# A change to a kernel

A Trainium2 kernel in raw Bass for eight cores. Each change is traced through the code before it is run; then its result is given, and at the end why.

## The inputs

From the reference program:

~~~python
kernel_name = 'mk_conv_seq_d4_conv_nhwc256_r4_e3513c'
~~~

The reference program's inputs, by name, type and shape, before any split over the cores:

~~~text
x: float32 [8, 56, 56, 64]
L0_conv_w_theta: float32 [64, 32]
L0_conv_b_theta: float32 [32]
L0_conv_w_phi: float32 [64, 32]
L0_conv_b_phi: float32 [32]
L0_conv_w_g: float32 [64, 32]
L0_conv_b_g: float32 [32]
L0_conv_w_out: float32 [32, 64]
L0_conv_b_out: float32 [64]
L1_conv_Wq: float32 [64, 64]
L1_conv_Wk: float32 [64, 64]
L1_conv_Wv1: float32 [64, 64]
L1_conv_Wv2: float32 [64, 64]
L1_conv_Wo: float32 [64, 64]
L1_conv_W1: float32 [64, 128]
L1_conv_b1: float32 [128]
L1_conv_W2: float32 [128, 64]
L1_conv_b2: float32 [64]
L1_conv_g_agg: float32 [64]
L1_conv_be_agg: float32 [64]
L1_conv_g_out: float32 [64]
L1_conv_be_out: float32 [64]
L2_conv_wqkv1: float32 [384, 64]
L2_conv_a1: float32 [1, 16]
L2_conv_g1: float32 [64]
L2_conv_b1: float32 [64]
L2_conv_wqkv2: float32 [384, 64]
L2_conv_a2: float32 [1, 16]
L2_conv_g2: float32 [64]
L2_conv_b2: float32 [64]
L2_conv_wqkv3: float32 [384, 64]
L2_conv_a3: float32 [1, 16]
L2_conv_g3: float32 [64]
L2_conv_b3: float32 [64]
L2_conv_wqkv4: float32 [384, 64]
L2_conv_a4: float32 [1, 16]
L2_conv_g4: float32 [64]
L2_conv_b4: float32 [64]
L2_conv_proj_w: float32 [64, 320]
L2_conv_proj_b: float32 [64]
L2_conv_gp: float32 [64]
L2_conv_bp: float32 [64]
L2_conv_edge_skel: int32 [2, 49]
L2_conv_edge_cay: int32 [2, 120]
L3_conv_w1: float32 [2, 8, 8, 8]
L3_conv_b1: float32 [2, 8, 8]
L3_conv_w2: float32 [2, 8, 8, 8]
L3_conv_b2: float32 [2, 8, 8]
~~~

## The kernel

This version passes the check below. Parts that the changes do not touch are left out, as marked.

~~~python
from contextlib import ExitStack
import numpy as np
import concourse.bass as bass
from concourse import mybir
F32 = mybir.dt.float32
BF16 = mybir.dt.bfloat16
ALU = mybir.AluOpType
ACT = mybir.ActivationFunctionType
AX = mybir.AxisListType
CORES = 8
B, H, W, C = 1, 56, 56, 64
N = H * W
P = 128
def on_chip(nc, ctx, signals, stage):
# ... lines 15 to 18 left out
    return buffer, semaphore, ctx.enter_context(nc.psum_tensor(f"{stage}_banks", [P, 8, 512], F32))
def shifted(ap, offset, dims):
    return bass.AP(ap.tensor, ap.offset + offset, [list(ap.ap[0])] + [list(d) for d in dims])
def wait_for(engine, signal, value):
    if value > 0:
        engine.wait_ge(signal, value)
X_FIRST = 8
X_PARTS = (2, 4)
def load_rows(queue, dst, x, first, rest):
    ROW, NT = 64, H // 2
    pixel = lambda u, t, rows, tiles: bass.AP(x.tensor, x.offset + (2 * t + u) * W * C, [[C, rows], [2 * W * C, tiles], [1, C]])
# ... lines 30 to 35 left out
def nonlocal_stage(nc, signals, x, w_both, w_g, w_out, identity, ident, tokens, later):
    D = w_both.shape[2]
    TT = 2 * W
    NT = N // TT
    ROW = 64
    NQ = 8 * W
    QC = N // NQ
    PER = NQ // TT
    KT = [P] * (N // P) + [N % P]
    NK = len(KT)
# ... lines 46 to 57 left out
    early = [("T", 0), ("T", 1), ("P", (THETA, 0)), ("P", (PHI, 0))]
    AHEAD = 2
    for c in range(1, QC):
        early += [("T", c + 1)] * (c + 1 < QC) + [("P", (PHI, c))] + [("A", (0, c - 1, t)) for t in range(PER)]
# ... lines 62 to 70 left out
    for c in range(QC):
        first = c * PAIRS
        if c + 1 < QC:
            beside[first + PAIRS - 2].append(("R", c + 1))
        if c + 2 < QC:
            beside[first + 2].append(("P", (THETA, c + 2)))
        beside[first + PAIRS].append(("Z", c))
        beside[min(first + PAIRS + 3, UNITS)].append(("Y", c))
    JOBS = early + [job for jobs in beside for job in jobs]
    AT = {job: n for n, job in enumerate(JOBS)}
    OWNER = {"T": "act", "P": "act", "G": "act", "A": "dve", "R": "act", "Z": "act", "Y": "dve"}
# ... lines 82 to 92 left out
    with ExitStack() as ctx:
# ... lines 94 to 102 left out
        part, nmax, left = sb("part", [TT, PER, QC]), sb("nmax", [TT, PER]), sb("left", [TT, 2, PER])
# ... lines 104 to 127 left out
        def _(pe):
# ... lines 129 to 133 left out
            def side_job(n):
# ... lines 135 to 138 left out
                if what == "T" and m == 0:
                    pe.wait_ge(ident_in, 16)
                    pe.wait_ge(x_first, 16 * X_PARTS[0])
                if what == "T" and m == X_FIRST // PER:
                    pe.wait_ge(x_rest, 16 * X_PARTS[1])
                if what == "T":
                    for k in range(PER):
                        mm = pe.transpose(bank[0:C, k * P:(k + 1) * P], x_in[:, m * PER + k, :], ident[:, :])
                if what == "P":
# ... lines 148 to 151 left out
                    pe.wait_ge(act_out, emptied(AT["T", c])[1])
                    mm = pe.matmul(bank[:, 0:NQ], w8[:, 4 * which:4 * which + 4, :].rearrange("p i d -> p (i d)"), xT[:, c * NQ:(c + 1) * NQ], start=True, stop=True)
                if what == "G":
                    tiles = G_PARTS[m]
                    pe.wait_ge(wg_in, 16)
                    pe.wait_ge(act_out, emptied(AT["T", min(2 * m + 1, QC - 1)])[1])
# ... lines 158 to 171 left out
                if what == "Y":
                    pe.wait_ge(y_ready, m + 1)
                    pe.wait_ge(act_out, emptied(AT["Z", m])[1])
# ... lines 175 to 177 left out
                if what == "Z":
# ... lines 179 to 181 left out
                    for k, (rows, tile) in enumerate(summed):
                        r = 32 * (k % 4)
                        mm = pe.matmul(bank[r:r + D, 0:NQ], ones[0:rows, :], tile, start=(k < 4), stop=(k + 4 >= len(summed)))
# ... lines 185 to 236 left out
            at = len(early)
            for n in range(UNITS + 1):
                jobs = list(range(at, at + len(beside[n])))
                at += len(jobs)
# ... lines 241 to 253 left out
        def _(act):
            act.dma_start(ident[:, :], identity).then_inc(ident_in, 16)
# ... lines 256 to 259 left out
            def side_job(n):
# ... lines 261 to 264 left out
                if what == "T":
                    act.activation(xT[0:C, m * NQ:(m + 1) * NQ].rearrange("p (r w) -> p r w", w=W),
                                   bank[0:C, :].rearrange("p (r w) -> p r w", w=ROW)[:, :, 0:W], ACT.Copy).then_inc(act_out, 1)
                if what == "P":
                    which, c = m
                    act.activation(projected[which][:, c * NQ:(c + 1) * NQ], bank[:, 0:NQ], ACT.Copy).then_inc(act_out, 1)
                if what == "R":
                    act.activation(less[:, m * NQ:(m + 1) * NQ], bank[0:LESS, 0:NQ], ACT.Copy).then_inc(act_out, 1)
                if what == "Z":
                    if m >= 2:
                        act.wait_ge(side_mm, AT["Y", m - 2] + 1)
                    act.activation(ysum[:, m % 2, :, 0:W], bank[:, 0:NQ].rearrange("p (r w) -> p r w", w=W), ACT.Copy).then_inc(act_out, 1)
                if what == "G":
                    full = [t for t in G_PARTS[m] if KT[t] == P]
                    ins = act.activation(g[:, full[0]:full[-1] + 1, :], bank[:, 0:len(full) * D].rearrange("p (m a) -> p m a", a=D), ACT.Copy)
                    if G_PARTS[m][-1] == NK - 1:
                        ins = act.activation(g[0:KT[-1], NK - 1, :], bank[0:KT[-1], len(full) * D:(len(full) + 1) * D], ACT.Copy)
                    ins.then_inc(act_out, 1)
            for n in range(len(early)):
                side_job(n)
            at = len(early)
            for n in range(UNITS + 1):
                if n < UNITS:
                    c, u = n // PAIRS, n % PAIRS
                    for m in pair(u):
                        i = tile_of(c, m)
                        act.wait_ge(score_mm, i + 1)
                        if i >= PROBS:
# ... lines 293 to 296 left out
                            else:
                                act.wait_ge(side_mm, AT["Z", cb] + 1)
                        act.activation(probs[0:KT[m], i % PROBS, :], ps[0:KT[m], S_BANKS[i % 4], 0:NQ], ACT.Exp).then_inc(probs_ready, 1)
                if n:
                    for _ in beside[n - 1]:
                        side_job(at)
                        at += 1
            for _ in beside[UNITS]:
                side_job(at)
                at += 1
        @block.vector
        def _(dve):
# ... lines 309 to 316 left out
            dve.tensor_copy(ident_b[:, :], ident[:, :]).then_inc(ident_b_made, 1)
            def side_job(n):
                what, m = JOBS[n]
                if what == "A":
                    c, kc, t = m
                    dve.wait_ge(side_mm, n + 1)
                    dve.tensor_reduce(part[:, t, kc:kc + 1], ps[0:TT, BANK[n], 0:NQ], AX.X, ALU.max).then_inc(dve_out, 1)
# ... lines 324 to 328 left out
            def maxima(c):
                STEPS = 5
                dve.tensor_reduce(nmax[:, :], part[:, :, :], AX.X, ALU.max, negate=True).then_inc(nmax_step, 1)
                rest = nmax[:, :]
                for n in range(PIECES):
                    dve.wait_ge(nmax_step, c * STEPS + 2 * n + 1)
                    ins = dve.tensor_copy(nmax_cols[:, :, :, n], rest.unsqueeze(2).broadcast_to([TT, PER, 2]))
                    if n == PIECES - 1:
                        ins.then_inc(nmax_ready, 1)
                        break
                    ins.then_inc(nmax_step, 1)
# ... lines 340 to 356 left out
            at = len(early)
            for n in range(UNITS + 1):
# ... lines 359 to 362 left out
                for _ in beside[n]:
                    side_job(at)
                    at += 1
        @block.gpsimd
        def _(pool):
# ... lines 368 to 370 left out
            for c in range(QC):
                to = added[:, c % 2, :]
                for m in range(1, ADDED):
                    pool.wait_ge(probs_ready, tile_of(c, m) + 1)
                    if m == 1 and c >= 2:
                        pool.wait_ge(side_mm, AT["Z", c - 2] + 1)
# ... lines 377 to 380 left out
                    pool.tensor_tensor(to, probs[:, tile_of(c, 0) % PROBS, :] if m == 1 else to, probs[:, tile_of(c, m) % PROBS, :], ALU.add).then_inc(adds_done, 1)
def triangle_stage(nc, signals, tokens, turned_or_nodes, k):
    HEADS, DK = 8, 8
    HH = HEADS // 2
    ROW = 64
    TT = 2 * ROW
    NT = H // 2
    CH = 8 * W
    NC = N // CH
    JP = 64
    PAD = JP * W
    GR = 4
    IIS = H // GR
    UI = 8
    NU = H // UI
# ... lines 396 to 402 left out
    FI = (8, IIS - 8)
# ... lines 404 to 407 left out
    DP = DK // 2
    DH = DK // 2
    PITCH = 2 * DK
    TL = 4
# ... lines 412 to 416 left out
    GROUPS = H // 4
# ... lines 418 to 420 left out
    GT = T2 // 2
# ... lines 422 to 424 left out
    ident, smask, wk, wq, wv, wo, w1, w2, b1c, rows, ones, evenodd = (k[n] for n in (
        "ident", "smask", "wk", "wq", "wv", "wo", "w1", "w2", "b1c", "rows", "ones", "evenodd"))
    with ExitStack() as ctx:
# ... lines 428 to 431 left out
        S = sb("S", [P, HH, JP, W])
# ... lines 433 to 435 left out
        E = area[:, 0:2 * TURNED].rearrange("p (b i l) -> p b i l", b=2, l=W)
        V1S = H * DP * PITCH
# ... lines 438 to 440 left out
        v1p, v2s = sb("v1p", [P, H, HH * DK]), sb("v2s", [P, HH, DK, W])
# ... lines 442 to 447 left out
        out_by = [ps[:, OUT_BANK + 2 * f:OUT_BANK + 2 * f + 2, 0:FI[f] * W].rearrange("p b (e x) -> p b e x", e=2) for f in range(2)]
        slot = lambda p: HH - 1 - p
        A = [S[:, slot(p), 0:IIS, :].rearrange("p j l -> p (j l)") for p in range(HH)]
# ... lines 451 to 453 left out
        yT = area[:, 0:H * ROW]
# ... lines 455 to 472 left out
        PREP = [("T", c) for c in range(NC)]
        for c in range(NC):
            PREP += [("K", c), ("Q", c)] + [("V", c // 2 - 1)] * (c % 2 == 0 and c > 0)
        FIRST_V = len(PREP)
        PREP += [("V", c) for c in range(3, NC)]
        BESIDE = {("max", 4): 3, ("max", 9): 4, ("exp", 4): 5, ("exp", 9): 6}
        PREP_BANK = [(V_BANKS + S_BANKS)[n % 8] if n < FIRST_V else V_BANKS[(n - FIRST_V) % 4] for n in range(len(PREP))]
        PREP_BY = {"T": lambda c: "act", "K": lambda c: K_BY[c], "Q": lambda c: "act" if K_BY[c] == "dve" else "dve", "V": lambda c: "act"}
# ... lines 481 to 516 left out
        def _(pe):
# ... lines 518 to 521 left out
            def prepare(n):
# ... lines 523 to 527 left out
                if what == "T":
                    for m in range(4):
                        mm = pe.transpose(pt[0:C, m * P:(m + 1) * P], x_t[:, 4 * c + m, :], ident[:, :])
                if what in "KQ":
                    if what == "K":
                        emptied(PREP_AT["T", c])
# ... lines 534 to 537 left out
                if what == "V":
# ... lines 539 to 558 left out
            for t in range(GROUPS):
# ... lines 560 to 562 left out
                if ("max", t) in BESIDE:
                    prepare(PREP_AT["V", BESIDE["max", t]])
            for t in range(GROUPS):
# ... lines 566 to 570 left out
                if ("exp", t) in BESIDE:
                    prepare(PREP_AT["V", BESIDE["exp", t]])
            def transposes(p, tls):
# ... lines 574 to 576 left out
                for tl in tls:
# ... lines 578 to 580 left out
                    for m in range(TL):
                        mm = pe.transpose(ps[0:JP, t_bank(p, tl), m * P:(m + 1) * P], shifted(S[:, slot(p), 0, :], TL * tl + m, [[W, JP]]), ident[:, :])
# ... lines 583 to 594 left out
            for p in range(HH):
# ... lines 596 to 598 left out
                for u in range(UNITS):
# ... lines 600 to 607 left out
                    for r in range(2):
                        bank, n, per = out_at(2 * ub + r)
                        for dp in range(DH // 2):
                            for g in range(GR):
                                d2 = dh * (DH // 2) + dp
                                at = DK + p % 2 * V1S + ((GR * (2 * ub + r) + g) * DP + d2) * PITCH - 2 * d2
                                mm = pe.matmul(ps[32 * g:32 * g + 2 * DK, bank, 0:2 * per * W].rearrange("p (e x) -> p e x", e=2)[:, :, n * W:(n + 1) * W],
                                               v1s_[:, at:at + 2 * DK], products[:, GR * r + g, 2 * dp:2 * dp + 2, :], start=(n == 0 and d2 == 0), stop=(n == per - 1 and d2 == DP - 1))
# ... lines 616 to 628 left out
            for n in range(4):
                if n % 2 == 0:
                    pe.wait_ge(wo_out, n + 2)
                for t in range(GT * n, GT * n + GT):
                    mm = pe.transpose(ps[0:TT, 2 + n, (t - GT * n) * C:(t - GT * n + 1) * C], yT[0:C, t * TT:(t + 1) * TT], ident[0:C, 0:C])
                mm.then_inc(y_mm, 1)
            def turn_h(c):
# ... lines 636 to 639 left out
                for t in range(*FT[c]):
                    m = t - FT[c][0]
                    mm = pe.transpose(ps[0:C, c % 2, m * TT:(m + 1) * TT], h1[:, t, :], ident[:, :])
# ... lines 643 to 661 left out
        def scaled_copy(engine, e, dst, src, scale):
            return engine.activation(dst, src, ACT.Copy, scale=scale) if e == "act" else engine.tensor_scalar(dst, src, scale, None, ALU.mult)
        def plain_copy(engine, e, dst, src):
            return engine.activation(dst, src, ACT.Copy) if e == "act" else engine.tensor_copy(dst, src)
        def keys_queries(engine, e, values_out=None):
            for n, (what, c) in enumerate(PREP[:FIRST_V]):
                pt, cols = ps[:, PREP_BANK[n], :], slice(c * CH, (c + 1) * CH)
                if what == "T" and e == "act":
                    engine.wait_ge(prep_mm, n + 1)
                    engine.activation(xT[0:C, cols].rearrange("p (r w) -> p r w", w=W), pt[0:C, :].rearrange("p (r w) -> p r w", w=ROW)[:, :, 0:W], ACT.Copy).then_inc(prep_act, 1)
                if what == "T" and e == "dve":
                    engine.wait_ge(prep_act, prepared(n)[1])
                    engine.tensor_copy(xT[C:2 * C, cols], xT[0:C, cols]).then_inc(x_twice, 1)
                if what == "V" and e == "act":
                    values_out(n)
                if what in "KQ" and PREP_BY[what](c) == e:
                    engine.wait_ge(prep_mm, n + 1)
                    if what == "K":
                        for m in range(HH):
                            ins = scaled_copy(engine, e, km[:, slot(m), cols], pt[:, 0:CH], smask[:, m:m + 1])
                    else:
                        ins = plain_copy(engine, e, qT[:, cols], pt[:, 0:CH])
                    ins.then_inc(prep_by[e], 1)
        def turns_out(engine, e, p, tl):
            engine.wait_ge(t_mm, p * NTL + tl + 1)
            for s in range(2):
                ins = plain_copy(engine, e, E[64 * s:64 * s + 64, p % 2, :, TL * tl:TL * tl + TL], ps[0:JP, t_bank(p, tl), :].rearrange("p (l s n) -> p s n l", l=TL, s=2)[:, s, 0:H, :])
            ins.then_inc(t_by[e], 1)
        @block.scalar
        def _(act):
            def values_out(n):
                c, pt = PREP[n][1], ps[:, PREP_BANK[n], :]
                act.wait_ge(prep_mm, n + 1)
                for s in range(2):
                    rows, cs = slice(64 * s, 64 * s + 64), slice(HH * DK * s, HH * DK * (s + 1))
                    act.activation(v1p[rows, 8 * c:8 * c + 8, :], pt[0:64, :].rearrange("p (i c) -> p i c", c=C)[:, :, cs], ACT.Copy)
                    ins = act.activation(v2s[rows, :, :, 8 * c:8 * c + 8].rearrange("p h d l -> p (h d) l"), pt[64:128, :].rearrange("p (l c) -> p c l", c=C)[:, cs, :], ACT.Copy)
                ins.then_inc(prep_act, 1)
            keys_queries(act, "act", values_out)
            for c in (3, 4):
                values_out(PREP_AT["V", c])
            for t in range(GROUPS):
                act.wait_ge(less_ready, t + 1)
                act.activation(S[:, :, 4 * t:4 * t + 4, :], S[:, :, 4 * t:4 * t + 4, :], ACT.Exp).then_inc(exp_done, 1)
                if ("exp", t) in BESIDE:
                    values_out(PREP_AT["V", BESIDE["exp", t]])
            def values_spread(p):
# ... lines 709 to 712 left out
                for s in range(2):
                    rows = slice(64 * s, 64 * s + 64)
                    ins = act.activation(shifted(v1s[p % 2][rows, :], s * DK, [[DP * PITCH, H], [PITCH, DP], [1, 2]]), v1p[rows, :, p * DK:p * DK + DK].rearrange("p i (d e) -> p i d e", e=2), ACT.Copy)
                ins.then_inc(v1s_done, 1)
            def values_near(p):
                if p:
                    act.wait_ge(dve_unit, p * OWNER.count("dve"))
                act.activation(v2_near, v2s[:, p, :, :], ACT.Copy).then_inc(v2_ready, 1)
# ... lines 721 to 725 left out
            def odd_only(p, f):
                act.wait_ge(used, p * UNITS + LAST_UNIT[f])
                act.activation(by_bank(A[p], f), out_by[f][:, :, 1, :], ACT.Copy, scale=evenodd[:, 1:2]).then_inc(odd_done, 1)
# ... lines 729 to 734 left out
            def zeros_round_wo():
                act.wait_ge(v1s_done, HH)
                act.activation(woz.rearrange("p g h c -> p (g h c)").rearrange("p (n q) -> p n q", q=P), ident[:, :].unsqueeze(1).broadcast_to([P, GR * HH * C // P, P]), ACT.Copy, scale=0.0).then_inc(woz_made, 1)
                act.wait_ge(woz_made, 1)
                for g in range(GR):
                    act.activation(woz[32 * g:32 * g + 32, g, :, :], wo[32 * g:32 * g + 32, :, :], ACT.Copy).then_inc(woz_made, 1)
# ... lines 741 to 757 left out
            for n in range(4):
                hf, gp = n // 2, n % 2
                act.wait_ge(wo_mm, n + 1)
                for m in range(2):
                    ins = act.activation(shifted(yT[0:C, :], (2 * gp + m + hf * (IIS // 2) * GR) * ROW, [[GR * ROW, IIS // 2], [1, W]]),
                                         ps[64 * m:64 * m + C, n % 2, 0:HC].rearrange("p (i l) -> p i l", l=W), ACT.Copy)
                ins.then_inc(wo_out, 1)
# ... lines 765 to 777 left out
            for h_ in range(2):
# ... lines 779 to 783 left out
                for c in cs:
                    a, b = FT[c]
                    act.wait_ge(hT_mm, c + 1)
                    act.activation(hT[0:C, a * TT:b * TT], ps[0:C, c % 2, 0:(b - a) * TT], ACT.Copy).then_inc(hT_out, 1)
# ... lines 788 to 793 left out
        def weighted(engine, p, u, values):
            ub, dh = u // 2, u % 2
            for at in buffer_before(p, u):
                engine.wait_ge(used, at)
            e = E[:, p % 2, UI * ub:UI * ub + UI, :].unsqueeze(2).broadcast_to([P, UI, DH, W])
            v = values[:, DH * dh:DH * dh + DH, :].unsqueeze(1).broadcast_to([P, UI, DH, W])
            return engine.tensor_tensor(buffer_of(p, u), e, v, ALU.mult)
        @block.gpsimd
        def _(pool):
            pool.memset(qT[:, N:PAD], 0.0).then_inc(pads_cleared, 1)
            pool.memset(S[:, :, H:JP, :], 0.0).then_inc(pads_cleared, 1)
# ... lines 805 to 814 left out
        def _(dve):
# ... lines 816 to 827 left out
            def less_maxima():
                dve.wait_ge(max_step, 2)
                for t in range(GROUPS):
                    dve.wait_ge(s_mm, t + 1)
                    to = S[:, :, 4 * t:4 * t + 4, :].rearrange("p h (b j) l -> p b j h l", b=2)
                    most = mx[:, 0, 0, :].rearrange("p (h l) -> p h l", h=HH).unsqueeze(1).unsqueeze(1).broadcast_to([P, 2, 2, HH, W])
                    dve.tensor_tensor(to, group(t).rearrange("p b j (h l) -> p b j h l", h=HH), most, ALU.subtract).then_inc(less_ready, 1)
# ... lines 835 to 840 left out
            def heads_out(p, f):
                n = 2 * p + f + 1
                even, to = out_by[f][:, :, 0, :], by_bank(A[p], f)
                dve.wait_ge(odd_done, n)
                dve.scalar_tensor_tensor(even, even, evenodd[:, 0:1], to, ALU.mult, ALU.add).then_inc(joined, 1)
                dve.wait_ge(joined, n)
                dve.wait_ge(rsum_done, n)
                dve.scalar_tensor_tensor(to, even, -1.0, by_bank(rsum[p], f), ALU.mult, ALU.mult).then_inc(half_done, 1)
# ... lines 849 to 871 left out
            def step(ins):
                nonlocal steps
                ins.then_inc(ln, 1)
                steps += 1
            def spread(src, dst, half_):
                ts = HALVES[half_]
                dve.wait_ge(ln, steps)
                step(dve.tensor_reduce(stat[:, 0, ts], src[:, ts, :], AX.X, ALU.add))
# ... lines 880 to 882 left out
                dve.tensor_tensor(dst[:, ts, :], src[:, ts, :], stat[:, 1, ts].unsqueeze(2).broadcast_to([P, T2, C]), ALU.add).then_inc(centred, 1)
# ... lines 884 to 889 left out
            def scaled(src, dst, gain, half_, n):
# ... lines 891 to 899 left out
                step(dve.tensor_tensor(src[:, ts, :], src[:, ts, :], stat[:, 3, ts].unsqueeze(2).broadcast_to([P, T2, C]), ALU.mult))
                dve.wait_ge(ln, steps)
                step(dve.tensor_tensor(src[:, ts, :], src[:, ts, :], rows[:, gain, :].unsqueeze(1).broadcast_to([P, T2, C]), ALU.mult))
                dve.wait_ge(ln, steps)
                return dve.tensor_tensor(dst, src[:, ts, :], rows[:, gain + 1, :].unsqueeze(1).broadcast_to([P, T2, C]), ALU.add)
            def added(dst, to, signal, n):
                ts = slice(GT * n, GT * n + GT)
                dve.wait_ge(signal, n + 1)
                step(dve.tensor_tensor(dst[:, ts, :], to[:, ts, :], ps[0:TT, 2 + n, 0:GT * C].rearrange("p (t c) -> p t c", c=C), ALU.add))
# ... lines 909 to 916 left out
            for half_, ts in enumerate(HALVES):
                dve.wait_ge(h_ready, half_ + 1)
                step(dve.tensor_tensor(t0[:, ts, :], h1[:, ts, :], rows[:, 0, :].unsqueeze(1).broadcast_to([P, T2, C]), ALU.add))
# ... lines 920 to 929 left out
def triangle_constants(nc, ctx, signals, a, nodes):
    DK, HH, GR = 8, 4, 4
    SCALE = 1.0 / float(DK) ** 0.5
    buffer = lambda name, shape: ctx.enter_context(nc.sbuf_tensor(f"tri_{name}", shape, F32))
    sem = lambda name: signals.enter_context(nc.semaphore(f"tri_{name}"))
    k = {"mask": buffer("mask", [P, 2 * HH]), "smask": buffer("smask", [P, HH]),
         "wo": buffer("wo", [P, HH, C]), "w2": buffer("w2", [2 * C, C]), "b1c": buffer("b1c", [P, 1]),
         "rows": buffer("rows", [P, 5, C]), "ones": buffer("ones", [P, 32]), "evenodd": buffer("evenodd", [P, 2])}
# ... lines 938 to 944 left out
    def load(queue):
# ... lines 946 to 949 left out
        for n in range(2):
            plain += [(k["wk"][0:C, n * C:(n + 1) * C], w("Wk")), (k["wq"][C:2 * C, n * C:(n + 1) * C], w("Wq"))]
            plain.append((k["wv"][n * C:(n + 1) * C, 0:C], w(("Wv1", "Wv2")[n])))
        for g in range(GR):
            for s in range(2):
                r = 32 * g + DK * s
                plain.append((k["wo"][r:r + DK, :, :], w("Wo")[s * HH * DK:(s + 1) * HH * DK, :].rearrange("(p d) c -> d p c", d=DK)))
        for n_, name in enumerate(("b2", "g_agg", "be_agg", "g_out", "be_out")):
            for r in ((0, P),) if n_ < 3 else ((0, W), (64, W)):
                plain.append((k["rows"][r[0]:r[0] + r[1], n_, :], w(name).unsqueeze(0).broadcast_to([r[1], C])))
        for dst, src in plain:
            queue.dma_start(dst, src).then_inc(loaded, 16)
        assert len(plain) == LOADS
        queue.wait_ge(loaded, 16 * LOADS)
    def clear(pool):
        for n, (dst, value) in enumerate(((k["mask"][:, :], 0.0), (wide[:, :, :], 0.0), (k["rows"][:, :, :], 0.0), (k["wo"][:, :, :], 0.0), (nodes, 0.0))):
# ... lines 966 to 978 left out
def graph_stage(nc, signals, nodes, tokens, ident, k_):
    L = 4
    HEADS, DH = 8, 8
    EPS = 1e-5
    STREAMS = 2
    T2 = H // 2 // STREAMS
    ES = k_["edges"]
    E = [ES[l % 2] for l in range(L)]
    TJ = [512 // (2 * e) for e in ES]
    NJ = [-(-T2 // TJ[l % 2]) for l in range(L)]
    NS = [(n + 3) // 4 for n in NJ]
    CW = [TJ[l % 2] * 2 * E[l] for l in range(L)]
    CMAX = max(CW)
    GT = 7
# ... lines 993 to 1005 left out
    for l in range(L):
        jobs = []
        for s_ in range(NS[l]):
            for t0 in range(0, TJ[l % 2], 2):
                nt = min(2, TJ[l % 2] - t0)
                nq = sum((4 * s_ + q) * TJ[l % 2] + t0 < T2 for q in range(4))
                jobs.append((s_, t0, nt, nq))
        TURNS.append(jobs)
    NTURN = [len(jobs) for jobs in TURNS]
# ... lines 1015 to 1018 left out
    with ExitStack() as ctx:
        sb, sem, ps = on_chip(nc, ctx, signals, "gat")
        wqk_, wvp_, wlast, ablk, rows, half, one, gat, scat = (k_[n] for n in ("wqk", "wvp", "wlast", "ablk", "rows", "half", "one", "gather", "scatter"))
# ... lines 1022 to 1052 left out
        def _(pe):
# ... lines 1054 to 1058 left out
            def turn(l, k, scored):
                wait(sig_done, l * STREAMS)
                for j in range(NT_):
                    if j:
                        wait(s_sub, scored)
                    for m in range(min(4, PAIRS - 4 * j)):
                        pair = X[:, k, 2 * (4 * j + m):2 * (4 * j + m) + 2, :].rearrange("p t c -> p (t c)")
                        mm = pe.transpose(ps[:, TURN_BANKS[j], m * P:(m + 1) * P], pair, ident[:, :])
                    mm.then_inc(turn_mm, 1)
            def turn_scores(l, k):
                turned, sbase = before(NTURN, l, k), before(NS, l, k)
                for j, (s_, t0, nt, nq) in enumerate(TURNS[l]):
                    wait(s_exp, sbase + s_ + 1)
                    if j:
                        wait(st_out, turned + j)
# ... lines 1074 to 1076 left out
                    for m in range(2 * nt):
                        mm = pe.transpose(ps[0:E[l], 7, m * P:(m + 1) * P], se[:, k, s_, (2 * t0 + m) * E[l]:(2 * t0 + m + 1) * E[l]], ident[:, :])
                    mm.then_inc(st_mm, 1)
            def front(l, k):
# ... lines 1081 to 1118 left out
                if l == 0 and k == 0:
                    wait(cleared, NCLEAR)
                    pe.matmul(ps[:, 6, :], ident[:, :], msg[:, :, :, :].rearrange("p b t c -> p (b t c)")[:, 0:512], start=True, stop=True).then_inc(spare_rows_zero, 1)
                scored = max((NJ[l] - 7) // 4 + 1, 0)
                turn(l, k, sbase + scored)
# ... lines 1124 to 1140 left out
            def back(l, k):
# ... lines 1142 to 1144 left out
                turned = before(NTURN, l, k)
                if k:
                    turn_scores(l, k)
                wait(st_out, turned + NTURN[l])
# ... lines 1149 to 1173 left out
            for k in range(STREAMS):
                wait(x_new, (L - 1) * STREAMS + k + 1)
                turn(L, k, SJ)
# ... lines 1177 to 1185 left out
        def _(act):
            act.wait_ge(cleared, NCLEAR)
            act.preload_act_table_set("natural_log_exp_and_others")
            def nodes_by_channels(l, k):
                for j in range(NT_):
                    act.wait_ge(turn_mm, xt_base(l, k) + j + 1)
                    act.activation(xT[:, k, 4 * j:min(4 * j + 4, PAIRS), :], ps[:, TURN_BANKS[j % len(TURN_BANKS)], 0:P * min(4, PAIRS - 4 * j)].rearrange("p (m n) -> p m n", n=P), ACT.Copy).then_inc(xT_out, 1)
            def scores_by_edge(l, k):
                g = l % 2
                lk = l * STREAMS + k
                turned = before(NTURN, l, k)
                for j, (s_, t0, nt, nq) in enumerate(TURNS[l]):
                    act.wait_ge(st_mm, turned + j + 1)
                    act.activation(shifted(sT[0:E[l], k, 0, 0, :], (4 * s_ * TJ[g] + t0) * 16, [[8, 2 * nt], [TJ[g] * 16, nq], [1, HEADS]]),
                                   ps[0:E[l], 7, 0:2 * nt * P].rearrange("p (m g h) -> p m g h", g=4, h=32)[:, :, 0:nq, 0:HEADS], ACT.Copy).then_inc(st_out, 1)
            def front(l, k):
# ... lines 1202 to 1229 left out
                for j in range(NP_):
                    act.wait_ge(acc_done, (l * STREAMS + k) * NP_ + j + 1)
                    act.activation(v2[:, k, 2 * j:2 * j + 2, :], ps[:, Z_BANKS[j % ZB], 0:384].rearrange("p (m n) -> p m n", n=192)[:, :, 2 * C:3 * C], ACT.Copy).then_inc(v2_out, 1)
# ... lines 1233 to 1257 left out
        def _(pool):
            def row(n):
                return rows[:, n, :].unsqueeze(1).broadcast_to([P, T2, C])
# ... lines 1261 to 1275 left out
        def _(dve):
# ... lines 1277 to 1345 left out
            def step(ins):
                nonlocal steps
                ins.then_inc(ln, 1)
# ... lines 1349 to 1361 left out
            def last_norm_end(k):
# ... lines 1363 to 1365 left out
                for n, op in ((2 * L + 1, ALU.mult), (2 * L + 2, ALU.add)):
                    step(dve.tensor_tensor(yn[:, k, :, :], yn[:, k, :, :], rows[:, n, :].unsqueeze(1).broadcast_to([P, T2, C]), op))
            def back(l, k):
# ... lines 1369 to 1382 left out
                def sums_out(gr):
                    dve.wait_ge(agg_mm, lk * 2 * NG + 2 * gr + 2)
                    r = rs[:, GT * HEADS * gr:GT * HEADS * (gr + 1)].unsqueeze(2).broadcast_to([P, GT * HEADS, DH])
                    ins = dve.tensor_tensor(y[:, GT * gr:GT * gr + GT, :].rearrange("p t (h d) -> p (t h) d", d=DH),
                                            ps[:, 4 + gr % 2, 0:GT * C].rearrange("p (n d) -> p n d", d=DH), r, ALU.mult)
                    ins.then_inc(agg_done, 1)
# ... lines 1389 to 1415 left out
            for k in range(STREAMS):
# ... lines 1417 to 1423 left out
                dve.tensor_tensor(y[:, :, :], acc[:, k, :, :], rows[:, 2 * L, :].unsqueeze(1).broadcast_to([P, T2, C]), ALU.add).then_inc(ln, 1)
# ... lines 1425 to 1431 left out
def graph_constants(nc, ctx, signals, a):
    L, BETA, J = 4, 0.8, W + 7
    T2 = H // 4
    edges = (a["L2_conv_edge_skel"], a["L2_conv_edge_cay"])
    ES = [e.shape[1] for e in edges]
    buffer = lambda name, shape, dt=F32: ctx.enter_context(nc.sbuf_tensor(f"gat_{name}", shape, dt))
    sem = lambda name: signals.enter_context(nc.semaphore(f"gat_{name}"))
    k = {"edges": ES, "wqk": buffer("wqk", [P, L, P]), "wvp": buffer("wvp", [P, L, 2, 3 * C]), "wlast": buffer("wlast", [P, 2, C]), "ablk": buffer("ablk", [P, L, 32]), "rows": buffer("rows", [P, 2 * L + 3, C]),
# ... lines 1440 to 1443 left out
    def later(ctx):
        buffer = lambda name, shape, dt=F32: ctx.enter_context(nc.sbuf_tensor(f"gat_{name}", shape, dt))
# ... lines 1446 to 1449 left out
        def load(queue):
# ... lines 1451 to 1455 left out
            for g, e in enumerate(edges):
                plain.append((ecol_i[0:ES[g], g:g + 1], e[0, :].unsqueeze(1)))
                plain += [(ends[g][d][:, :], e[d:d + 1, :].broadcast_to([P, ES[g]])) for d in range(2)]
            names = [f"L2_conv_{x}{l}" for l in (1, 2, 3, 4) for x in "gb"] + ["L2_conv_proj_b", "L2_conv_gp", "L2_conv_bp"]
            plain += [(k["rows"][:, n, :], a[name].unsqueeze(0).broadcast_to([P, C])) for n, name in enumerate(names)]
            assert len(plain) == LOADS
            for dst, src in plain:
                queue.dma_start(dst, src).then_inc(loaded, 16)
            queue.wait_ge(loaded, 16 * LOADS)
        def clear(pool):
            flat = [(k["wvp"][:, :, :, :], 0.0), (k["wlast"][:, :, :], 0.0), (ecol_i[:, :], 0), (k["half"][:, :], -0.5), (k["one"][:, :], 1.0), (k["scatter"][:, :, :], 0.0)]
            flat += [(k["gather"][g][d][:, :], 0.0) for g in range(2) for d in range(2)]
            for n, (dst, value) in enumerate(flat):
                pool.memset(dst, value).then_inc(cleared, 1)
                pool.wait_ge(cleared, n + 1)
        def make(dve):
            dve.wait_ge(loaded, 16 * LOADS)
            dve.wait_ge(cleared, CLEARED)
            steps = 0
            def step(ins):
                nonlocal steps
                ins.then_inc(chained, 1)
                steps += 1
                dve.wait_ge(chained, steps)
            for g in range(2):
                for d in range(2):
                    e = erow[:, g, d, 0:ES[g]]
                    step(dve.tensor_scalar(neg[:, 0:ES[g]], ends[g][d][:, :], 0.0, float(J), ALU.is_lt, ALU.mult))
                    step(dve.tensor_tensor(e, neg[:, 0:ES[g]], ends[g][d][:, :], ALU.add))
                    for u in range(2):
                        dve.tensor_scalar(k["gather"][g][d][64 * u:64 * u + 64, u * ES[g]:(u + 1) * ES[g]], e[64 * u:64 * u + 64, :], rowj[64 * u:64 * u + 64, 0:1], None, ALU.is_equal)
            step(dve.tensor_scalar(neg[:, 0:2], ecol_i[:, :], 0.0, float(J), ALU.is_lt, ALU.mult))
            step(dve.tensor_tensor(ecol[:, :], neg[:, 0:2], ecol_i[:, :], ALU.add))
            for g in range(2):
                dve.tensor_scalar(k["scatter"][0:ES[g], g, :], iota[0:ES[g], :], ecol[0:ES[g], g:g + 1], None, ALU.is_equal)
            for l in range(L):
                dve.tensor_scalar(k["ablk"][:, l, :], hmask[:, :], acol[:, l:l + 1], None, ALU.mult)
            dve.tensor_scalar(k["wvp"][:, :, :, 0:C], k["wvp"][:, :, :, 0:C], 1.0 - BETA, None, ALU.mult)
            dve.tensor_scalar(k["wvp"][:, :, :, 2 * C:3 * C], k["wvp"][:, :, :, 2 * C:3 * C], BETA, None, ALU.mult)
# ... lines 1495 to 1501 stand in the diff
    sem = lambda name: signals.enter_context(nc.semaphore(f"fft_{name}"))
    k = {"tab": buffer("tab", [P, sum(n for _, n in DFT_PARTS)]), "w": [buffer("w1", [P, D]), buffer("w2", [P, D])], "b": [buffer("b1", [P, 1]), buffer("b2", [P, 1])]}
    loaded, cleared = sem("loaded"), sem("rows_cleared")
    LOADS = 5
    def later(tokens):
        def load(queue):
            for dst, src in ((k["tab"], "dft"), (k["w"][0], "fourier_w1"), (k["w"][1], "fourier_w2"), (k["b"][0], "fourier_b1"), (k["b"][1], "fourier_b2")):
                queue.dma_start(dst[:, :], a[src]).then_inc(loaded, 16)
            queue.wait_ge(loaded, 16 * LOADS)
        def clear(pool):
            pool.memset(tokens[:, H // 2:, :], 0.0).then_inc(cleared, 1)
            pool.wait_ge(cleared, 1)
        def make(dve):
            dve.wait_ge(loaded, 16 * LOADS)
            for w in k["w"]:
                dve.tensor_scalar(w[C:D, 0:C], w[C:D, 0:C], -1.0, None, ALU.mult)
        return load, clear, make
    return k, later
def fourier_stage(nc, signals, x, ident, k, out):
    LAMBDA = 0.01
    T, ROW = 32, 64
    FREQ = KW * KH
    HALF = [FREQ // 2, FREQ - FREQ // 2]
    KWS = [17, KW - 17]
    LO, HI = 0, 64
# ... lines 1527 to 1533 stand in the diff
        for j in range(n):
            OWNERS.append({"dense1": ("act",), "dense2": ("dve",), "back_w": ("dve",), "along_h": (("act", "dve")[j % 2],)}.get(name, ("act", "dve")))
    def copied(e, job):
        return sum(e in who for who in OWNERS[:job])
    o, TAB = 0, {}
    for name, n in DFT_PARTS:
        TAB[name], o = slice(o, o + n), o + n
    tab, wd, bd = k["tab"], k["w"], k["b"]
    with ExitStack() as ctx:
        sb, sem, ps = on_chip(nc, ctx, signals, "fft")
        Z = sb("Z", [P, C, KW])
        S = sb("S", [P, KW, KH])
        S1 = sb("S1", [P, FREQ])
        S2 = sb("S2", [P, KW, KH])
        clip = sb("clip", [P, 2, HALF[1]])
        turned = sb("turned", [P, KW, C])
        V = sb("V", [P, C, H])
        Y = sb("Y", [P, H // 2, C])
        cleared, mm_done, stored = sem("cleared"), sem("mm_done"), sem("stored")
        out_by = {e: sem(f"{e}_out") for e in ("act", "dve")}
        clipped, shrunk = sem("clipped"), sem("shrunk")
        block = ctx.enter_context(nc.Block())
        tabs = lambda name, rows=slice(0, P): tab[rows, TAB[name]]
        @block.sync
        def _(sp):
            image = out[0].rearrange("(t u) w c -> u w t c", u=2)
            for j in range(LAST):
                sp.wait_ge(out_by["dve"], copied("dve", FIRST["back_w"] + j + 1))
                for u in range(2):
                    ts = slice(GT * j, GT * j + GT)
                    sp.dma_start(image[u, :, ts, :], Y[ROW * u:ROW * u + W, ts, :]).then_inc(stored, 16)
            sp.wait_ge(stored, 16 * 2 * LAST)
        @block.tensor
        def _(pe):
            def bank(name, j):
                job = FIRST[name] + j
                if job >= BANKS:
                    for e in OWNERS[job - BANKS]:
                        pe.wait_ge(out_by[e], copied(e, job - BANKS + 1))
                return ps[:, job % BANKS, :]
            def done(name):
# ... lines 1575 to 1587 stand in the diff
                at = bank("along_h", j)
                for m in range(KWS[j]):
                    for lo, part in ((LO, "h_real"), (HI, "h_imag")):
                        mm = pe.matmul(at[lo:lo + C, m * KH:(m + 1) * KH], Z[:, :, KWS[0] * j + m], tabs(part), start=True, stop=True)
                mm.then_inc(mm_done, 1)
            for name, before, src, w in (("dense1", "along_h", S[:, :, :].rearrange("p a b -> p (a b)"), wd[0]), ("dense2", "dense1", S1[:, :], wd[1])):
                done(before)
                for j in range(2):
# ... lines 1596 to 1614 stand in the diff
                at = bank("back_w", j)
                for u in range(2):
# ... lines 1617 to 1642 stand in the diff
                    v = S2[:, :, :].rearrange("p a b -> p (a b)")[:, cols]
                    c = clip[:, j, 0:HALF[j]]
                    engine.tensor_scalar(v, at[:, 0:HALF[j]], bd[1][:, 0:1], None, ALU.add).then_inc(out_by[e], 1)
                    engine.wait_ge(out_by[e], copied(e, job + 1))
                    engine.tensor_scalar(c, v, LAMBDA, -LAMBDA, ALU.min, ALU.max).then_inc(clipped, 1)
                    engine.wait_ge(clipped, j + 1)
                    engine.tensor_tensor(v, v, c, ALU.subtract).then_inc(shrunk, 1)
                if name == "back_w":
                    ts = slice(GT * j, GT * j + GT)
                    engine.tensor_tensor(Y[:, ts, :].rearrange("p t c -> p c t"), at[:, 0:C * GT].rearrange("p (c t) -> p c t", t=GT),
# ... lines 1653 to 1662 stand in the diff
            pool.wait_ge(cleared, 1)
            pool.memset(V[:, :, :], 0.0).then_inc(cleared, 1)
def dft_tables():
    kw, kh = np.arange(KW), np.arange(H - KH, H)
    h_in = np.concatenate([np.arange(u, H, 2) for u in range(2)])
    def wave(rows, cols):
        turn = 2.0 * np.pi * (np.outer(rows, cols) % W) / W
        s = np.sin(turn)
        return np.cos(turn) / np.sqrt(W), np.where(np.abs(s) < 1e-12, 0.0, s) / np.sqrt(W)
    def by_32(m):
        padded = np.zeros((64, m.shape[1]))
        padded[0:H // 2], padded[32:32 + H // 2] = m[0:H // 2], m[H // 2:]
        return padded
# ... lines 1676 to 1683 stand in the diff
        for first, parts in ((0, upper), (64, lower)):
            m = parts[name]
            table[first:first + m.shape[0], at:at + m.shape[1]] = m
        at += n
    return table
def conv_sequence(nc, a, out):
    with ExitStack() as signals, ExitStack() as ctx:
        buffer = lambda name, shape: ctx.enter_context(nc.sbuf_tensor(name, shape, F32))
        ident = buffer("ident", [P, P])
        tokens = buffer("tokens", [P, 32, C])
        nodes = buffer("nodes", [P, 2 * C * H // 2])
        tri, *tri_later = triangle_constants(nc, ctx, signals, a, nodes[:, :])
        gat, gat_later = graph_constants(nc, ctx, signals, a)
        fft, fft_later = fourier_constants(nc, ctx, signals, a)
        rows = tokens[:, 0:H // 2, :]
        def later(ctx):
            loads, clears, makes = zip(tri_later, gat_later(ctx), fft_later(tokens))
            def each(fs):
                def all_of(engine):
                    for f in fs:
                        f(engine)
                return all_of
            return each(loads), each(clears), each(makes)
        nonlocal_stage(nc, signals, a["x"], a["nonlocal_w_both"], a["nonlocal_w_g"], a["nonlocal_w_out"], a["identity"], ident, rows, later)
        triangle_stage(nc, signals, rows, nodes[:, :], {**tri, "ident": ident})
        graph_stage(nc, signals, nodes[:, :], rows, ident, gat)
        fourier_stage(nc, signals, tokens, ident, fft, out)
def laid_out(inputs):
    a = {k: np.ascontiguousarray(v) for k, v in inputs.items()}
    w = {k: a.pop("L0_conv_" + k) for k in ("w_theta", "b_theta", "w_phi", "b_phi", "w_g", "b_g", "w_out", "b_out")}
    with_bias = lambda k: np.concatenate([w["w_" + k], w["b_" + k][None]], 0)
    a["nonlocal_w_both"] = np.stack([with_bias(k) for k in ("theta", "phi") for _ in range(4)], 1)
    a["nonlocal_w_g"] = with_bias("g")
    a["nonlocal_w_out"] = np.zeros((P, 2, C + 1), np.float32)
    for r in range(0, P, 32):
        a["nonlocal_w_out"][r:r + 32, 0, 0:C] = w["w_out"]
        a["nonlocal_w_out"][r, 1, 0:C], a["nonlocal_w_out"][r, 1, C] = w["b_out"], 1.0
    proj = a.pop("L2_conv_proj_w")
    wqk, wvp, acols = [], [], []
    for l in range(4):
        w = a.pop(f"L2_conv_wqkv{l + 1}").reshape(8, 48, C)
        q, k, v1, v2 = (w[:, s].reshape(-1, C) for s in (slice(0, 16), slice(16, 32), slice(32, 40), slice(40, 48)))
        wqk.append(np.concatenate([q.T, k.T], 0))
        wvp.append(np.concatenate([v1.T, proj[:, C * l:C * (l + 1)].T, v2.T], 1))
        acols.append(np.tile(a.pop(f"L2_conv_a{l + 1}")[0], 8))
    wvp.append(np.concatenate([proj[:, 4 * C:].T, np.zeros((C, 2 * C), np.float32)], 1))
    a["graph_wqk"], a["graph_wvp"], a["graph_a"] = np.stack(wqk), np.stack(wvp), np.stack(acols, 1)
    for n in (1, 2):
        w = a.pop(f"L3_conv_w{n}")
        m = np.zeros((2, 8, 8, 2, 8, 8), np.float32)
# ... lines 1734 to 1739 left out
    a["identity"] = np.eye(P, dtype=np.float32)
    a["row_of"] = (np.arange(P) % 64).astype(np.float32)[:, None]
    a["iota_row"] = np.tile(np.arange(64, dtype=np.float32), (P, 1))
    a["head_mask"] = np.kron(np.eye(8, dtype=np.float32), np.ones((8, 1), np.float32))
    a["even_odd"] = np.tile(np.eye(2, dtype=np.float32), (P // 2, 1))
    a["head_mask16"] = np.kron(np.eye(8, 32, dtype=np.float32), np.ones((16, 1), np.float32))
    return a
def kernel(**inputs):
# ... lines 1748 to 1750 left out
    x = np.ascontiguousarray(inputs["x"])
    arrays, args = {}, {}
    for name, v in laid_out(inputs).items():
        v = np.ascontiguousarray(v[0:1] if name == "x" else v)
        arrays[f"in_{name}_dram"] = v
        args[name] = nc.dram_tensor(f"in_{name}_dram", v.shape, mybir.dt.from_np(v.dtype), kind="ExternalInput").ap()
    out = nc.dram_tensor("out_0_dram", (B, H, W, C), F32, kind="ExternalOutput").ap()
    conv_sequence(nc, args, out)
    r = _run(nc, [{**arrays, "in_x_dram": x[core:core + 1]} for core in range(CORES)], core_ids=list(range(CORES)))
    return np.concatenate([r.results[core]["out_0_dram"] for core in range(CORES)], axis=0)
~~~

## The check

Each version is built for the chip and then run in the instruction-level simulator with its race detector on. The run must end, and the outputs must be finite and agree with the reference within bounds. A version can fail by a data race, a semaphore race, a deadlock, NaN or inf, wrong values, a read of memory that it has not written, or a refusal by the build. The simulator fills memory that was never written with NaN and refuses most reads of bytes that still belong to an earlier tile.

## Change 1, to the kernel above

~~~diff
--- before.py
+++ after.py
@@ -1495,7 +1495,7 @@
         return load, clear, make
     return k, later
 KW, KH = W // 2 + 1, H // 2 + 1
-DFT_PARTS = [("w_real", KW), ("w_imag", KW), ("h_real", KH), ("h_imag", KH), ("back_h_real", H), ("back_h_imag", H), ("back_w", 64)]
+DFT_PARTS = [("w", 2 * KW), ("h_real", KH), ("h_imag", KH), ("back_h", 2 * H), ("back_w", 64)]
 def fourier_constants(nc, ctx, signals, a):
     D = 2 * C
     buffer = lambda name, shape: ctx.enter_context(nc.sbuf_tensor(f"fft_{name}", shape, F32))
@@ -1527,7 +1527,8 @@
     BANKS = 8
     GT = 7
     LAST = H // 2 // GT
-    STAGE = [("along_w", 4), ("along_h", 2), ("dense1", 2), ("dense2", 2), ("turn", 4), ("back_h", 8), ("back_w", LAST)]
+    W_C, TURN_KW, BACK_C = 8, 4, 16
+    STAGE = [("along_w", C // W_C), ("along_h", 2), ("dense1", 2), ("dense2", 2), ("turn", -(-KW // TURN_KW)), ("back_h", C // BACK_C), ("back_w", LAST)]
     FIRST, OWNERS = {}, []
     for name, n in STAGE:
         FIRST[name] = len(OWNERS)
@@ -1575,13 +1576,12 @@
                 for e in ("act", "dve"):
                     if copied(e, FIRST[name] + dict(STAGE)[name]):
                         pe.wait_ge(out_by[e], copied(e, FIRST[name] + dict(STAGE)[name]))
-            for j in range(4):
+            for j in range(C // W_C):
                 at = bank("along_w", j)
-                for m in range(16):
+                for m in range(W_C):
                     for u in range(2):
                         rows = slice(ROW * u, ROW * u + W)
-                        for lo, part in ((LO, "w_real"), (HI, "w_imag")):
-                            mm = pe.matmul(at[lo + T * u:lo + T * u + T, m * KW:(m + 1) * KW], x[rows, :, 16 * j + m], tabs(part, rows), start=True, stop=True)
+                        mm = pe.matmul(at[T * u:T * u + T, m * 2 * KW:(m + 1) * 2 * KW], x[rows, :, W_C * j + m], tabs("w", rows), start=True, stop=True)
                 mm.then_inc(mm_done, 1)
             done("along_w")
             for j in range(2):
@@ -1596,19 +1596,19 @@
                     cols = slice(HALF[0] * j, HALF[0] * j + HALF[j])
                     pe.matmul(bank(name, j)[:, 0:HALF[j]], w[:, :], src[:, cols], start=True, stop=True).then_inc(mm_done, 1)
             pe.wait_ge(shrunk, 2)
-            for j in range(4):
+            for j in range(dict(STAGE)["turn"]):
                 at = bank("turn", j)
-                for kw in range(8 * j, min(8 * j + 8, KW)):
-                    for lo in (LO, HI):
-                        mm = pe.matmul(at[lo:lo + KH, (kw - 8 * j) * C:(kw - 8 * j + 1) * C], S2[lo:lo + C, kw, :], ident[lo:lo + C, lo:lo + C], start=True, stop=True)
+                for kw in range(TURN_KW * j, min(TURN_KW * j + TURN_KW, KW)):
+                    m = kw - TURN_KW * j
+                    mm = pe.transpose(at[0:KH, m * P:(m + 1) * P], S2[:, kw, :], ident[:, :])
                 mm.then_inc(mm_done, 1)
             done("turn")
             pe.wait_ge(cleared, 2)
-            for j in range(8):
+            for j in range(C // BACK_C):
                 at = bank("back_h", j)
-                for m in range(8):
-                    for lo, part in ((LO, "back_h_real"), (HI, "back_h_imag")):
-                        mm = pe.matmul(at[lo:lo + KW, m * H:(m + 1) * H], turned[:, :, 8 * j + m], tabs(part), start=True, stop=True)
+                for m in range(BACK_C // 4):
+                    for g in range(4):
+                        mm = pe.matmul(at[T * g:T * g + KW, m * 2 * H:(m + 1) * 2 * H], turned[:, :, BACK_C * j + 4 * m + g], tabs("back_h"), start=True, stop=True)
                 mm.then_inc(mm_done, 1)
             done("back_h")
             for j in range(LAST):
@@ -1617,26 +1617,31 @@
                     t = H // 2 * u + GT * j
                     mm = pe.matmul(at[ROW * u:ROW * u + ROW, 0:C * GT], tabs("back_w"), V[:, :, t:t + GT], start=True, stop=True)
                 mm.then_inc(mm_done, 1)
-        def copies(engine, e, copy):
+        def copies(engine, e, copied_to):
+            copy = lambda to, src: copied_to(to, src).then_inc(out_by[e], 1)
             for name, j in [(name, j) for name, count in STAGE for j in range(count)]:
                 job = FIRST[name] + j
                 if e not in OWNERS[job]:
                     continue
                 engine.wait_ge(mm_done, job + 1)
                 at = ps[:, job % BANKS, :]
-                lo = LO if e == "act" else HI
+                lo, part = (LO, 0) if e == "act" else (HI, 1)
                 cols = slice(HALF[0] * j, HALF[0] * j + HALF[j % 2])
                 if name == "along_w":
-                    copy(Z[lo:lo + 2 * T, 16 * j:16 * j + 16, :], at[lo:lo + 2 * T, 0:16 * KW].rearrange("p (c n) -> p c n", n=KW))
+                    copy(Z[lo:lo + 2 * T, W_C * j:W_C * j + W_C, :], at[0:2 * T, 0:W_C * 2 * KW].rearrange("p (c r n) -> p c r n", r=2, n=KW)[:, :, part, :])
                 if name == "along_h":
                     copy(S[:, KWS[0] * j:KWS[0] * j + KWS[j], :], at[:, 0:KWS[j] * KH].rearrange("p (a b) -> p a b", b=KH))
                 if name == "turn":
-                    m = min(8, KW - 8 * j)
+                    m = min(TURN_KW, KW - TURN_KW * j)
                     if j == 0:
                         engine.wait_ge(cleared, 2)
-                    copy(turned[lo:lo + KH, 8 * j:8 * j + m, :], at[lo:lo + KH, 0:m * C].rearrange("p (a b) -> p a b", b=C))
+                    copy(turned[lo:lo + KH, TURN_KW * j:TURN_KW * j + m, :], at[0:KH, 0:m * P].rearrange("p (n r c) -> p n r c", r=2, c=C)[:, :, part, :])
                 if name == "back_h":
-                    copy(V[lo:lo + KW, 8 * j:8 * j + 8, :], at[lo:lo + KW, 0:8 * H].rearrange("p (a b) -> p a b", b=H))
+                    m = BACK_C // 4
+                    for g in range(4):
+                        c = BACK_C * j + g
+                        ins = copied_to(V[lo:lo + KW, c:c + BACK_C - 3:4, :], at[T * g:T * g + KW, 0:m * 2 * H].rearrange("p (a r h) -> p a r h", r=2, h=H)[:, :, part, :])
+                    ins.then_inc(out_by[e], 1)
                 if name == "dense1":
                     engine.activation(S1[:, cols], at[:, 0:HALF[j]], ACT.Relu, bias=bd[0][:, 0:1]).then_inc(out_by[e], 1)
                 if name == "dense2":
@@ -1653,10 +1658,10 @@
                                          x[:, ts, :].rearrange("p t c -> p c t"), ALU.add).then_inc(out_by[e], 1)
         @block.scalar
         def _(act):
-            copies(act, "act", lambda to, src: act.activation(to, src, ACT.Copy).then_inc(out_by["act"], 1))
+            copies(act, "act", lambda to, src: act.activation(to, src, ACT.Copy))
         @block.vector
         def _(dve):
-            copies(dve, "dve", lambda to, src: dve.tensor_copy(to, src).then_inc(out_by["dve"], 1))
+            copies(dve, "dve", lambda to, src: dve.tensor_copy(to, src))
         @block.gpsimd
         def _(pool):
             pool.memset(turned[:, :, :], 0.0).then_inc(cleared, 1)
@@ -1676,8 +1681,9 @@
     c1, s1 = wave(np.arange(W), kw)
     c2, s2 = wave(h_in, kh)
     both = np.where((kw == 0) | (kw == W // 2), 1.0, 2.0)[:, None]
-    upper = {"w_real": c1, "w_imag": -s1, "h_real": by_32(c2), "h_imag": by_32(-s2), "back_h_real": c2.T, "back_h_imag": s2.T, "back_w": both * c1.T}
-    lower = {"w_real": c1, "w_imag": -s1, "h_real": by_32(s2), "h_imag": by_32(c2), "back_h_real": -s2.T, "back_h_imag": c2.T, "back_w": -both * s1.T}
+    w = np.concatenate([c1, -s1], 1)
+    upper = {"w": w, "h_real": by_32(c2), "h_imag": by_32(-s2), "back_h": np.concatenate([c2.T, s2.T], 1), "back_w": both * c1.T}
+    lower = {"w": w, "h_real": by_32(s2), "h_imag": by_32(c2), "back_h": np.concatenate([-s2.T, c2.T], 1), "back_w": -both * s1.T}
     table = np.zeros((P, sum(n for _, n in DFT_PARTS)), np.float32)
     at = 0
     for name, n in DFT_PARTS:
~~~

### Trace

1. Hunks in order.
- `DFT_PARTS`: real and imaginary tables merge into `w` (58) and `back_h` (112).
- `STAGE`: along_w goes from 4 jobs to 8, turn from 4 to 8, back_h from 8 to 4.
- PE along_w: one matmul per (m, u) into partitions `T * u` to `T * u + T`, 58 columns.
- PE turn: a full 128-partition transpose into `at[0:KH, ...]`.
- PE back_h: four channel groups at partitions `T * g`.
- `copies`: new source slices for along_w, turn and back_h; the increment moves into `copy`, or onto the last copy of back_h.
- Lambdas lose `then_inc`; the table construction concatenates.

2. Table widths. Before: 29+29+29+29+56+56+64 = 292. After: 58+29+29+112+64 = 292. `tab` keeps its size. Upper `back_h` is `[c2.T, s2.T]` and lower is `[-s2.T, c2.T]`, so columns 0:56 are the old real part and 56:112 the old imaginary part, in both halves. `w` is `[c1, -s1]` in both halves. These values match.

3. Job numbers. Counts are 8, 2, 2, 2, 8, 4, 4, so FIRST is along_w 0, along_h 8, dense1 10, dense2 12, turn 14, back_h 22, back_w 26, with 30 jobs in all. Each PE job makes one `mm_done` increment and consumers wait for `job + 1`. `LAST` is 28/7 = 4. `bank` waits on the owners of `job - 8`. Turn job 14 takes bank 6 after job 6 is copied; job 20 takes bank 4 after dense2 job 12, whose dve increment sits on the instruction that reads the bank. Back_h job 22 takes bank 6 after turn job 14. No bank is overwritten before its readers signal.

4. along_w by hand. j = 0 writes columns 0:464 of bank 0, within 512, and j = 7 uses channels 56 to 63. For u = 0 the output is partitions 0:32, for u = 1 it is 32:64. Every output has `start=True` and nothing accumulates, so clearing bits costs nothing. The source view (c, r, n) with `part` 0 or 1 gives `[64, 8, 29]`, matching `Z[lo:lo + 64, 8j:8j + 8, :]`. Real lands in Z[0:64] and imaginary in Z[64:128], as along_h expects. Could the two row tiles collide? u = 0 and u = 1 write separate quadrants, so not by bank × quadrant.

5. turn by hand. Input `S2[:, kw, :]` is [128, 29], output [29, 128], fp32, identity 128×128. j = 0 covers kw 0..3 and fills 512 columns exactly. j = 7 covers only kw 28, and the copy has m = min(4, 29 - 28) = 1. Transposed columns 0:64 are the real channels and 64:128 the imaginary ones, which `r=2, c=C` selects. `pe.wait_ge(shrunk, 2)` still precedes the transposes. The copies still wait for `cleared` 2 at j = 0.

6. back_h by hand. Outputs start at partitions 0, 32, 64 and 96, 29 rows each. The nonlocal stage already places outputs at `32 * (k % 4)`, so such starts build. Columns reach 4·112 = 448. At j = 0, g = 3, m = 3 the channel is 15; the copy writes `V[..., 3:16:4]` = 3, 7, 11, 15, four entries against a = 4. At j = 3, g = 3 the slice is 51:64:4 = 51, 55, 59, 63. No channel is missed.

7. Increments. `copy` adds one per job. In back_h only the fourth copy carries the increment. Do the first three finish before it? The Trainium skill describes the ScalarE and VectorE queues as strict FIFO, and the printed `values_out` signals several copies through its last one. Owners' counts of one per job fit `copied`. The wait targets are reachable, so no deadlock is visible.

8. Which engines read each bank at one time? `OWNERS` defaults to `("act", "dve")`, which covers along_w, turn and back_h. Before, with `lo` 0 for act and 64 for dve, act read `at[0:64]` and dve `at[64:128]`: different quadrants. After, both along_w copies read `at[0:2 * T]`. For job 0 act reads partitions 0:64 of bank 0, and dve reads the same partitions of bank 0, columns 29:58 of each 58. Both wait only on `mm_done` ≥ 1.

9. Does some line separate them? `out_by["act"]` and `out_by["dve"]` are awaited by PE, not by each other. Act's only waits in along_w are for `mm_done`, and dve's likewise. Both become ready on the same increment. The columns differ, but the Trainium skill's PSUM page says two engines on one bank × quadrant at the same time collide, two reads and disjoint columns included, with wrong data for the readers.

10. The same shape recurs. In turn both engines read `at[0:KH]`, quadrant 0. In back_h both read `at[T * g:T * g + KW]` for g in the same order, so they meet in each quadrant. Elsewhere along_h alternates owners and dense1 and dense2 have one owner each, which stays clean. Destinations Z, turned and V remain disjoint through `lo`.

11. Weighing: arithmetic, shapes, coverage and semaphore counts all hold. The remaining fault is the unordered act and dve access to one bank and quadrant, first met at along_w job 0 and repeated across three stages. No printed line orders it. Whether the detector flags a pair of reads is the uncertainty; if it does not, the version should give right values. The forecast is a PSUM bank conflict between ScalarE and VectorE.

Verdict before the run: it fails with a data race (chance of passing: 36 in 100).

### Result

The version failed with a data race.

~~~text
PsumBankConflict: PSUM bank conflict (core 0): Activation READ(fft_banks) and the earlier DVE READ(fft_banks) both use PSUM bank 0, partitions 0-31, and nothing orders them: the earlier instruction is DVE instruction #839 and engine Activation is only synchronized with DVE instructions through #838.
Prior Instruction I-9121 : DVE TensorCopy wait:S[fft_mm_done]>=1 out=[dt.float32@fft_Z_set+118784:[[1856, 64], [1, 232]]] in=[dt.float32@fft_banks_set+29:[[4096, 64], [58, 8], [1, 29]]]  update:S[fft_dve_out]++1
Current Instruction I-9060 : ACT Activation wait:S[fft_mm_done]>=1 out=[dt.float32@fft_Z_set:[[1856, 64], [1, 232]]] in=[dt.float32@fft_banks_set:[[4096, 64], [58, 8], [1, 29]], 0, 1, 0] func=ActivationFunctionType.Copy  update:S[fft_act_out]++1
~~~

## Trying a fix

Step 8 found it: the message's bank 0, partitions 0-31, is along_w job 0, where both reads wait only for `fft_mm_done` >= 1 and DVE #839 is unordered. Step 10's turn and back_h share the slip. Each job needs one reader, which copies both halves.

~~~diff
--- before.py
+++ after.py
@@ -1534,5 +1534,5 @@
         FIRST[name] = len(OWNERS)
         for j in range(n):
-            OWNERS.append({"dense1": ("act",), "dense2": ("dve",), "back_w": ("dve",), "along_h": (("act", "dve")[j % 2],)}.get(name, ("act", "dve")))
+            OWNERS.append({"dense1": ("act",), "dense2": ("dve",), "back_w": ("dve",)}.get(name, (("act", "dve")[j % 2],)))
     def copied(e, job):
         return sum(e in who for who in OWNERS[:job])
@@ -1626,20 +1626,25 @@
                 engine.wait_ge(mm_done, job + 1)
                 at = ps[:, job % BANKS, :]
-                lo, part = (LO, 0) if e == "act" else (HI, 1)
+                halves = ((LO, 0), (HI, 1))
                 cols = slice(HALF[0] * j, HALF[0] * j + HALF[j % 2])
                 if name == "along_w":
-                    copy(Z[lo:lo + 2 * T, W_C * j:W_C * j + W_C, :], at[0:2 * T, 0:W_C * 2 * KW].rearrange("p (c r n) -> p c r n", r=2, n=KW)[:, :, part, :])
+                    for lo, part in halves:
+                        ins = copied_to(Z[lo:lo + 2 * T, W_C * j:W_C * j + W_C, :], at[0:2 * T, 0:W_C * 2 * KW].rearrange("p (c r n) -> p c r n", r=2, n=KW)[:, :, part, :])
+                    ins.then_inc(out_by[e], 1)
                 if name == "along_h":
                     copy(S[:, KWS[0] * j:KWS[0] * j + KWS[j], :], at[:, 0:KWS[j] * KH].rearrange("p (a b) -> p a b", b=KH))
                 if name == "turn":
                     m = min(TURN_KW, KW - TURN_KW * j)
-                    if j == 0:
+                    if j < 2:
                         engine.wait_ge(cleared, 2)
-                    copy(turned[lo:lo + KH, TURN_KW * j:TURN_KW * j + m, :], at[0:KH, 0:m * P].rearrange("p (n r c) -> p n r c", r=2, c=C)[:, :, part, :])
+                    for lo, part in halves:
+                        ins = copied_to(turned[lo:lo + KH, TURN_KW * j:TURN_KW * j + m, :], at[0:KH, 0:m * P].rearrange("p (n r c) -> p n r c", r=2, c=C)[:, :, part, :])
+                    ins.then_inc(out_by[e], 1)
                 if name == "back_h":
                     m = BACK_C // 4
                     for g in range(4):
                         c = BACK_C * j + g
-                        ins = copied_to(V[lo:lo + KW, c:c + BACK_C - 3:4, :], at[T * g:T * g + KW, 0:m * 2 * H].rearrange("p (a r h) -> p a r h", r=2, h=H)[:, :, part, :])
+                        for lo, part in halves:
+                            ins = copied_to(V[lo:lo + KW, c:c + BACK_C - 3:4, :], at[T * g:T * g + KW, 0:m * 2 * H].rearrange("p (a r h) -> p a r h", r=2, h=H)[:, :, part, :])
                     ins.then_inc(out_by[e], 1)
                 if name == "dense1":
~~~

Jobs alternate between the engines, so each bank has one reader, and `bank` and `done` take their counts from `OWNERS`. One increment on a job's last copy keeps those counts exact. The vector engine's first turn job is now j = 1, so `j < 2` keeps both engines behind the clearing of `turned` and `V`. The merged matmuls and tables stay. The remaining risk is a hidden fault in the new matmul layouts or the strided copies into `V`. Chance of passing: 91 in 100.

The patched version passed the check.

The run confirms the patch, which cures the fault: each job of `along_w`, `turn` and `back_h` now has one reader, so the two engines work on different banks. The patched version was not run on a chip. The merged matmuls and tables stay. Given up is the overlap of both engines copying halves of one job. One reader per job is one cure and not the only one: a wait between the two engines' reads of a bank would also order them. The hunks for `turn` and `back_h`, and the wait under `j < 2`, were tested only together with the rest. The printed lines show no further place to mend.

## Why change 1 failed

The PSUM page of the Trainium skill decides it: two engines on one bank and quadrant at once collide, reads against reads and disjoint columns included.

Before the change, `lo` was applied to the PSUM side too, as in `at[lo:lo + 2 * T, ...]`, so the partition split kept the engines in different quadrants and no wait between them was needed.

A chip would be harmed whenever the reads overlap: the page reports `PSUM_COLLISION`, status 1004 and wrong data for readers.

The trace in hindsight. The forecast was right, and steps 8 and 9 decided it. The result settles step 11's doubt, "Whether the detector flags a pair of reads": it does. Step 10's further places, `turn` and `back_h`, have the same shape, but the run stopped before them. The counts recheck: 30 jobs, 292 table columns, 464 and 448 bank columns.

To carry over. When a change moves data that two engines read from separate PSUM partitions into separate columns of the same partitions, check whether both engines still read one bank and quadrant with no wait between them, even if both only read.
